# A change to a kernel

A Trainium2 kernel in Tile for eight cores. Each change is traced through the code before it is run; then its result is given, and at the end why.

## The reference

~~~python
import numpy as np
import jax
import jax.numpy as jnp
def _softmax(x, axis=-1):
    return jax.nn.softmax(x, axis=axis)
def _gelu(x):
    return jax.nn.gelu(x, approximate=True)
def _silu(x):
    return jax.nn.silu(x)
def _sigmoid(x):
    return jax.nn.sigmoid(x)
def _layernorm(x, axis=-1, eps=1e-5):
    m = jnp.mean(x, axis=axis, keepdims=True)
    v = jnp.var(x, axis=axis, keepdims=True)
    return (x - m) / jnp.sqrt(v + eps)
def _scatter_add(tgt, idx, src, axis=0):
    return tgt.at[idx].add(src)
def _segment_sum(src, seg, n):
    return jax.ops.segment_sum(src, seg, n)
kernel_name = 'mk_adj_resnorm_d1_adj_256_13a3ee'
def setup_float32(seed: int = 0):
    np.random.seed(seed)
    _w = jnp.asarray
    def _rec_inputs():
        import jax
        import jax.numpy as jnp
        _gk = jax.random.key(0)
        x = 7.22e-05 + 1 * jax.random.normal(jax.random.fold_in(_gk, 1), (8, 4096, 256), jnp.float32)
        _w = (1.0 + jnp.arange(4096, dtype=jnp.float32)) ** -0.5
        _w = _w / _w.mean()
        _pij = jnp.clip(0.00195312 * _w[:, None] * _w[None, :], 0.0, 1.0)
        _a = jax.random.uniform(jax.random.fold_in(_gk, 2), (4096, 4096)) < _pij
        _a = jnp.logical_or(_a, jnp.swapaxes(_a, -1, -2))
        _a = jnp.logical_or(_a, jnp.eye(4096, dtype=bool))
        _af = _a.astype(jnp.float32)
        _af = _af * jax.random.uniform(jax.random.fold_in(_gk, 3), (4096, 4096), jnp.float32, 0.05, 0.119748)
        adj = _af
        return x, adj
    x, adj = _rec_inputs()
    def _L0_gnn_setup():
        import jax, jax.numpy as jnp
        import numpy as np
        B, N, F_IN, F_OUT = (8, 4096, 256, 256)
        key = jax.random.key(0)
        k1, k2, k3 = jax.random.split(key, 3)
        H = jax.random.normal(k1, (B, N, F_IN), dtype=jnp.float32)
        W = jax.random.normal(k2, (F_IN, F_OUT), dtype=jnp.float32) * (1.0 / np.sqrt(F_IN))
        A = jax.random.normal(k3, (N, N), dtype=jnp.float32) * (1.414 * np.sqrt(2.0 / (N + N)))
        return {'H': H, 'W': W, 'A': A}
    _L0_gnn_all = _L0_gnn_setup()
    _L0_gnn_in = {k: v for k, v in _L0_gnn_all.items() if k in ('W', )}
    del _L0_gnn_all
    return {
        "x": x,
        "adj": adj,
        "L0_gnn_W": _L0_gnn_in["W"],
    }
def reference_float32(x, adj, L0_gnn_W):
    import jax
    import jax.numpy as jnp
    def _L0_gnn_ref(H, W, A):
        import jax, jax.numpy as jnp
        import numpy as np
        B, N, F_IN, F_OUT = (8, 4096, 256, 256)
        HW = jnp.einsum('bnf,fo->bno', H, W)
        A_norm = jax.nn.relu((A + A.T) * 0.5)
        D = jnp.sum(A_norm, axis=1)
        D_safe = jnp.where(D > 0, D, 1.0)
        d_inv_sqrt = jnp.where(D > 0, D_safe ** (-0.5), 0.0)
        DAD = d_inv_sqrt[:, None] * A_norm * d_inv_sqrt[None, :]
        L_norm = jnp.eye(N, dtype=H.dtype) - DAD
        out = jnp.einsum('nm,bmo->bno', L_norm, HW)
        return jax.nn.relu(out)
    x = _layernorm(x + _L0_gnn_ref(x, L0_gnn_W, adj), axis=-1)
    return x
def setup_inputs():
    return {k: jnp.asarray(v).astype(jnp.bfloat16) for k, v in setup_float32(0).items()}
def reference(**inputs):
    out = reference_float32(**{k: v.astype(jnp.float32) for k, v in inputs.items()})
    return jax.tree.map(lambda v: v.astype(jnp.bfloat16), out)
~~~

## The kernel

This version passes the check below.

~~~python
from concourse import bass, mybir
from concourse.libnrt import PhysicalAddress, get_dma_mask_from_physical, logical_to_physical_core_id
from concourse.masks import make_identity
ACT = mybir.ActivationFunctionType
ALU = mybir.AluOpType
F32 = mybir.dt.float32
BF16 = mybir.dt.bfloat16
B, N, F = 8, 4096, 256
P = 128
G = 8
SL = N // G
J = SL // P
BP = B // 2
GROUPS = [list(range(8))]
def input_shard_spec():
    return {"x": (None, ("core_a", "core_b", "hbm"), None)}
def kernel(tc, ins, outs):
    nc = tc.nc
    x, adj, w, out = ins["x"], ins["adj"], ins["L0_gnn_W"], outs[0]
    pid = nc.partition_id()
    from contextlib import ExitStack, contextmanager
    with ExitStack() as ctx:
        const = ctx.enter_context(tc.tile_pool(name="const", bufs=1))
        big = ctx.enter_context(tc.tile_pool(name="big", bufs=1))
        ident = const.tile([P, P], BF16, name="ident")
        make_identity(nc, ident[:])
        wt = const.tile([P, 2, F], BF16, name="wt")
        nc.sync.dma_start(out=wt[:], in_=w.rearrange("(c p) o -> p c o", p=P))
        xo = big.tile([P, B, J, F], BF16, name="xo")
        def load_x(bp):
            nc.sync.dma_start(
                out=xo[:, 2 * bp:2 * bp + 2].rearrange("p b j f -> p b (j f)"),
                in_=x[2 * bp:2 * bp + 2].rearrange("b (p j) f -> p b (j f)", j=J),
            )
        load_x(0)
        load_x(1)
        eps = const.tile([P, 1], F32, name="eps")
        nc.vector.memset(eps[:], 1e-5)
        warm = const.tile([P, 1], F32, name="warm")
        nc.scalar.activation(warm[:], eps[:], ACT.Sqrt)
        ones = const.tile([P, J], BF16, name="ones")
        nc.vector.memset(ones[:], 1.0)
        zeros = const.tile([P, P], BF16, name="zeros")
        nc.vector.memset(zeros[:], 0.0)
        S = big.tile([P, G * J, SL], BF16, name="S")
        hown = [big.tile([P, J, 2 * F], BF16, name=f"hown{bp}") for bp in range(BP)]
        blk = [big.tile([P, 2, G, 2 * F], BF16, name=f"blk{n}") for n in range(4)]
        S1 = big.tile([P, G, 2, 2 * P], BF16, name="S1")
        S2 = big.tile([P, G, 2, 2 * P], BF16, name="S2")
        S4 = big.tile([P, G, 2, 2 * P], BF16, name="S4")
        Sv = S[:].rearrange("p (g j) n -> p g j n", g=G)
        A11, A12 = Sv[:, :, 0:2, 0:2 * P], Sv[:, :, 2:4, 0:2 * P]
        A21, A22 = Sv[:, :, 0:2, 2 * P:4 * P], Sv[:, :, 2:4, 2 * P:4 * P]
        def row_combos(g):
            nc.vector.tensor_tensor(out=S1[:, g], in0=A21[:, g], in1=A22[:, g], op=ALU.add)
            nc.vector.tensor_tensor(out=S2[:, g], in0=S1[:, g], in1=A11[:, g], op=ALU.subtract)
            nc.vector.tensor_tensor(out=S4[:, g], in0=A12[:, g], in1=S2[:, g], op=ALU.subtract)
            nc.vector.tensor_tensor(out=A21[:, g], in0=A11[:, g], in1=A21[:, g], op=ALU.subtract)
        hsp = ctx.enter_context(tc.tile_pool(name="hsp", bufs=4))
        slab = ctx.enter_context(tc.tile_pool(name="slab", bufs=8))
        dsum = const.tile([P, J], F32, name="dsum")
        dinv = const.tile([P, J], F32, name="dinv")
        dneg = const.tile([P, J], F32, name="dneg")
        def project(bp, pools):
            xtp, pst, psa = pools
            for j2 in range(J // 2):
                xt = xtp.tile([P, 2, 2, 2, P], BF16, name="xt")
                for jj in range(2):
                    pt = pst.tile([P, 2, 2, P], BF16, name="pt")
                    for b in range(2):
                        for c in range(2):
                            nc.tensor.transpose(
                                pt[:, b, c],
                                xo[:, 2 * bp + b, 2 * j2 + jj, c * P:(c + 1) * P],
                                ident[:])
                    nc.scalar.copy(xt[:, jj], pt[:])
                for jj in range(2):
                    ph = psa.tile([P, 2 * F], F32, name="pa")
                    for b in range(2):
                        for c in range(2):
                            nc.tensor.matmul(
                                ph[:, b * F:(b + 1) * F], lhsT=xt[:, jj, b, c],
                                rhs=wt[:, c], start=c == 0, stop=c == 1)
                    if jj:
                        nc.vector.tensor_copy(hown[bp][:, 2 * j2 + jj], ph[:])
                    else:
                        nc.scalar.copy(hown[bp][:, 2 * j2 + jj], ph[:])
        psm0 = ctx.enter_context(tc.tile_pool(name="psm0", bufs=1, space=bass.MemoryType.PSUM))
        with ExitStack() as st:
            stage = st.enter_context(tc.tile_pool(name="stage", bufs=4, reuse_waits="tile"))
            xtp = st.enter_context(tc.tile_pool(name="xtp", reuse_waits="tile", bufs=2))
            pst = st.enter_context(tc.tile_pool(name="pst", reuse_waits="tile", bufs=2, space=bass.MemoryType.PSUM))
            psa = st.enter_context(tc.tile_pool(name="psa", reuse_waits="tile", bufs=3, space=bass.MemoryType.PSUM))
            psd = st.enter_context(tc.tile_pool(name="psd", reuse_waits="tile", bufs=1, space=bass.MemoryType.PSUM))
            pools = (xtp, pst, psa)
            arow = adj[bass.ds(pid * SL, SL), :].rearrange("(p i) (g m) -> g p i m", i=J, g=G)
            acol = adj[:, bass.ds(pid * SL, SL)].rearrange("(g p j) n -> g p j n", g=G, j=J)
            ars, acs = [], []
            with tc.manual_schedule(engines={mybir.EngineType.SP}):
                for g in range(G):
                    ar = stage.tile([P, J, SL], BF16, name="ar")
                    ac = stage.tile([P, J, SL], BF16, name="ac")
                    nc.sync.dma_start(out=ac[:], in_=acol[g])
                    nc.sync.dma_start(out=ar[:], in_=arow[g])
                    ars.append(ar)
                    acs.append(ac)
                load_x(2)
                load_x(3)
            dps = psd.tile([P, J], F32, name="dps")
            nc.tensor.matmul(dps[:], lhsT=zeros[:], rhs=ones[:], start=True, stop=False)
            def degree(k):
                for i in range(J):
                    nc.tensor.matmul(dps[:, i:i + 1], lhsT=S[:, k, i * P:(i + 1) * P], rhs=ones[:, 0:1],
                                     start=False, stop=k == G * J - 1 and i == J - 1)
            LAG = 3
            project(0, pools)
            project(1, pools)
            for g in range(G):
                for j in range(J):
                    pa = psa.tile([P, SL], F32, name="pa")
                    nc.tensor.matmul(pa[:], lhsT=ident[:],
                                     rhs=acs[g][:, j].rearrange("m (p i) -> m i p", i=J),
                                     start=True, stop=False)
                    for i in range(J):
                        nc.tensor.matmul(
                            pa[:, i * P:(i + 1) * P],
                            lhsT=ars[g][:, i].rearrange("n (p j) -> n j p", j=J)[:, j],
                            rhs=ident[:], start=False, stop=i == J - 1)
                    k = g * J + j
                    if j < 3:
                        nc.scalar.activation(S[:, k], pa[:], ACT.Relu)
                    else:
                        nc.vector.tensor_scalar(S[:, k], pa[:], 0.0, None, op0=ALU.max)
                    if k >= LAG:
                        degree(k - LAG)
                if g:
                    row_combos(g - 1)
            for k in range(G * J - LAG, G * J):
                degree(k)
            def gather(quads):
                with tc.collective(replica_groups=GROUPS, shared_outs=[t[:] for _, _, t in quads],
                                   sems=2 * len(quads)) as cc:
                    incs = []
                    for q, (bp, half, t) in enumerate(quads):
                        for jj in range(2):
                            j = 2 * half + jj
                            hs = hsp.tile([P, 2 * F], BF16, name="hs")
                            nc.vector.tensor_scalar(hs[:], hown[bp][:, j], dinv[:, j:j + 1], None,
                                                    op0=ALU.mult)
                            incs.append(cc.remote_dma_broadcast_einops(
                                t[:, jj], hs[:], remote_sem=cc.sems[2 * q + jj],
                                repeat="R p f -> S p R f"))
                    for q, (bp, half, t) in enumerate(quads):
                        for jj in range(2):
                            cc.wait_inc(cc.sems[2 * q + jj], incs[2 * q + jj], acquire=[t[:, jj]])
            with tc.high_priority():
                nc.vector.tensor_copy(dsum[:], dps[:])
                nc.vector.scalar_tensor_tensor(dsum[:], dsum[:], 0.0, dsum[:], op0=ALU.is_le, op1=ALU.add)
                nc.vector.reciprocal(dsum[:], dsum[:])
                nc.scalar.activation(dinv[:], dsum[:], ACT.Sqrt)
                gather([(0, 0, blk[0]), (0, 1, blk[1]), (1, 0, blk[2]), (1, 1, blk[3])])
            nc.vector.tensor_scalar(dneg[:], dinv[:], -1.0, None, op0=ALU.mult)
            row_combos(G - 1)
            project(2, pools)
            project(3, pools)
        late = ctx.enter_context(tc.tile_pool(name="late", bufs=1))
        work = ctx.enter_context(tc.tile_pool(name="work", bufs=3))
        small = ctx.enter_context(tc.tile_pool(name="small", bufs=4))
        psm = ctx.enter_context(tc.tile_pool(name="psm", bufs=6, space=bass.MemoryType.PSUM))
        X = late.tile([P, 2, G, 2 * F], BF16, name="X")
        FULL = (0, 2 * F)
        def product(a, t, pool, by_half=False, parts=((0, FULL), (1, FULL))):
            tiles = [pool.tile([P, 2 * F], F32, name=f"pm{n}" if pool is psm0 else "pm") for n in range(len(parts))]
            steps = [(n, jj) for n in range(len(parts)) for jj in range(2)]
            if by_half:
                steps.sort(key=lambda s: s[1])
            for n, jj in steps:
                i, (lo, hi) = parts[n]
                for g in range(G):
                    nc.tensor.matmul(
                        tiles[n][:, lo:hi], lhsT=a[:, g, jj, i * P:(i + 1) * P], rhs=t[:, jj, g, lo:hi],
                        start=jj == 0 and g == 0, stop=jj == 1 and g == G - 1)
            return tiles
        def combine(dst, a, b, op, *halves):
            for jj, gh in halves:
                s = slice(gh * G // 2, (gh + 1) * G // 2)
                nc.vector.tensor_tensor(out=dst[:, jj, s], in0=a[:, jj, s], in1=b[:, jj, s], op=op)
        def scaled_add(dst, pm, row, add):
            nc.vector.scalar_tensor_tensor(dst, pm, dneg[:, row:row + 1], add, op0=ALU.mult, op1=ALU.add)
        class Piece:
            def __init__(self, pm, row, add, bp, bs, on_act=True):
                self.pm, self.row, self.add, self.bp, self.bs = pm, row, add, bp, bs
                self.on_act = on_act
                nb = self.nb = len(bs)
                c = slice(bs[0] * F, (bs[-1] + 1) * F)
                self.y = y = work.tile([P, 2, F], F32, name="y")
                self.o = slab.tile([P, nb, F], BF16, name="o")
                self.rs = rs = small.tile([P, 2], F32, name="rs")
                scaled_add(y[:, :nb].rearrange("p b f -> p (b f)"), pm[:, c], row, add[:, c])
                if on_act:
                    self.mu = mu = small.tile([P, 2], F32, name="mu")
                    sq = small.tile([P, 2], F32, name="sq")
                    for b in range(nb):
                        nc.vector.scalar_tensor_tensor(
                            y[:, b], y[:, b], 0.0, xo[:, 2 * bp + bs[b], row],
                            op0=ALU.max, op1=ALU.add, accum_out=mu[:, b:b + 1])
                    nc.vector.tensor_scalar(mu[:, :nb], mu[:, :nb], -1.0 / F, None, op0=ALU.mult)
                    for b in range(nb):
                        nc.scalar.activation(self.o[:, b], y[:, b], ACT.Square, bias=mu[:, b:b + 1],
                                             accum_out=sq[:, b:b + 1])
                    nc.scalar.activation(rs[:, :nb], sq[:, :nb], ACT.Sqrt, bias=eps[:], scale=1.0 / F)
                    return
                nc.vector.scalar_tensor_tensor(
                    y[:, :nb], y[:, :nb], 0.0, xo[:, 2 * bp + bs[0]:2 * bp + bs[-1] + 1, row],
                    op0=ALU.max, op1=ALU.add)
                st = small.tile([P, 2, 6], F32, name="st")
                self.mv = mv = small.tile([P, 2, 2], F32, name="mv")
                for b in range(nb):
                    nc.vector.bn_stats(st[:, b], y[:, b])
                for b in range(nb):
                    nc.vector.bn_aggr(mv[:, b], st[:, b])
                nc.scalar.activation(rs[:, :nb], mv[:, :nb, 1], ACT.Sqrt, bias=eps[:])
            def normalise(self):
                nb, rs, o, y = self.nb, self.rs, self.o, self.y
                nc.vector.reciprocal(rs[:, :nb], rs[:, :nb])
                if not self.on_act:
                    for b in range(nb):
                        nc.vector.tensor_scalar(o[:, b], y[:, b], self.mv[:, b, 0:1], rs[:, b:b + 1],
                                                op0=ALU.subtract, op1=ALU.mult)
                    return
                ms = small.tile([P, 2], F32, name="ms")
                nc.vector.tensor_tensor(out=ms[:, :nb], in0=self.mu[:, :nb], in1=rs[:, :nb], op=ALU.mult)
                for b in range(nb):
                    nc.scalar.activation(o[:, b], y[:, b], ACT.Identity, bias=ms[:, b:b + 1], scale=rs[:, b:b + 1])
        names = iter(range(100))
        @contextmanager
        def outputs(shapes, room=None):
            if room is None:
                lands = [nc.dram_tensor(f"land{next(names)}", [G, P, nb, F], BF16) for nb in shapes]
                shared = [t[:] for t in lands]
                lands = [t[:].rearrange("r p b f -> p r b f") for t in lands]
            else:
                flat = room[:].rearrange("p j g o -> p (j g o)")
                ends = [sum(shapes[:n]) * G * F for n in range(len(shapes) + 1)]
                lands = [flat[:, lo:hi].rearrange("p (r b f) -> p r b f", r=G, f=F)
                         for lo, hi in zip(ends, ends[1:])]
                shared = [flat[:, :ends[-1]]]
            with tc.collective(replica_groups=GROUPS, shared_outs=shared, sems=len(lands),
                               stream="out", alternate_barrier_sems=True) as cc:
                yield cc, iter(zip(lands, cc.sems)), room is None
        def send(target, piece):
            o, row, bp, bs = piece.o, piece.row, piece.bp, piece.bs
            cc, free, in_dram = target
            slots, sem = next(free)
            for arm in tc.SwitchCoreId([mybir.EngineType.Pool], n=256):
                rank = arm.logical % 8
                if rank == 0:
                    cc.wait_entry_barrier(synchronizes=[slots])
                    total = 0
                    for r in range(1, 8):
                        src = logical_to_physical_core_id(arm.logical + r, arm.node_id_4, trn_type="TRN2")
                        total += bin(get_dma_mask_from_physical(src, arm.pa.phys)).count("1")
                    cc.wait_inc(sem, total, acquire=[slots[:, 1:G]])
                else:
                    dst = logical_to_physical_core_id(arm.logical - rank, arm.node_id_4, trn_type="TRN2")
                    pa = PhysicalAddress.from_phys(dst)
                    cc.remote_dma(
                        slots[:, rank].rearrange("p b f -> p (b f)"), o[:].rearrange("p b f -> p (b f)"),
                        remote_sem=sem, pid=pa.pnc, routing_id=pa.rid,
                        dma_engine_mask=get_dma_mask_from_physical(arm.pa.phys, dst))
            dst = out[2 * bp + bs[0]:2 * bp + bs[-1] + 1].rearrange("b (q i) f -> q b i f", i=J)[:, :, row]
            nc.sync.dma_start(out=dst[:P], in_=o[:], cond=pid == 0)
            if in_dram:
                nc.sync.dma_start(out=dst[P:], in_=slots[:, 1:G].rearrange("p r b f -> (r p) b f"), cond=pid == 0)
            else:
                for n in range(len(bs)):
                    nc.sync.dma_start(out=dst[P:, n].rearrange("(r p) f -> p r f", p=P), in_=slots[:, 1:G, n],
                                      cond=pid == 0)
        both = (0, 1)
        ALL = ((0, 0), (0, 1), (1, 0), (1, 1))
        def absorb(pm, i, *qs):
            for q, row in qs:
                scaled_add(q[i][:], pm[i][:], row + i, q[i][:])
        def unit(u):
            L, R = 2 * u, 2 * u + 1
            B11, B21, B12, B22, T = (blk[0], blk[1], blk[2], blk[3], X) if u == 0 else (blk[0], blk[3], X, blk[2], blk[1])
            Q11, Q12, Q21, Q22 = [[late.tile([P, 2 * F], F32, name=f"q{n}{i}") for i in range(2)] for n in range(4)]
            room = lambda t: None if u == 0 else t
            P1 = product(A11, B11, psm0, by_half=u == 0)
            for i in range(2):
                scaled_add(Q11[i][:], P1[i][:], i, hown[L][:, i])
                scaled_add(Q12[i][:], P1[i][:], i, hown[R][:, i])
                scaled_add(Q21[i][:], P1[i][:], 2 + i, hown[L][:, 2 + i])
                scaled_add(Q22[i][:], P1[i][:], 2 + i, hown[R][:, 2 + i])
            P2 = product(A12, B21, psm)
            combine(T, B12, B11, ALU.subtract, *ALL[:2])
            c0 = Piece(P2[0], 0, Q11[0], L, both)
            combine(T, B12, B11, ALU.subtract, *ALL[2:])
            c0.normalise()
            c1 = Piece(P2[1], 1, Q11[1], L, both)
            with outputs((2, 2), room(B11)) as target:
                send(target, c0)
                c1.normalise()
                send(target, c1)
            P5 = product(S1, T, psm)
            combine(B12, B22, B12, ALU.subtract, *ALL[:2])
            absorb(P5, 0, (Q22, 2), (Q12, 0))
            combine(B12, B22, B12, ALU.subtract, *ALL[2:])
            absorb(P5, 1, (Q22, 2), (Q12, 0))
            P3 = product(S4, B22, psm)
            combine(T, B22, T, ALU.subtract, *ALL)
            absorb(P3, 0, (Q12, 0))
            if u == 0:
                gather([(2, 0, B11), (2, 1, B22)])
            combine(B21, B21, T, ALU.subtract, *ALL[:3])
            absorb(P3, 1, (Q12, 0))
            combine(B21, B21, T, ALU.subtract, *ALL[3:])
            P6 = product(S2, T, psm)
            c0 = Piece(P6[0], 0, Q12[0], R, both)
            absorb(P6, 0, (Q22, 2), (Q21, 2))
            c0.normalise()
            c1 = Piece(P6[1], 1, Q12[1], R, both)
            absorb(P6, 1, (Q22, 2), (Q21, 2))
            with outputs((2, 2), room(B22)) as target:
                send(target, c0)
                c1.normalise()
                send(target, c1)
            P7 = product(A21, B12, psm)
            c0 = Piece(P7[0], 2, Q22[0], R, both)
            absorb(P7, 0, (Q21, 2))
            c0.normalise()
            c1 = Piece(P7[1], 3, Q22[1], R, both)
            absorb(P7, 1, (Q21, 2))
            if u == 0:
                c1.normalise()
                gather([(3, 0, T), (3, 1, B12)])
                P4 = product(A22, B21, psm)
                d0 = Piece(P4[0], 2, Q21[0], L, both)
                d0.normalise()
                d1 = Piece(P4[1], 3, Q21[1], L, both)
                d1.normalise()
                with outputs((2, 2, 2, 2)) as target:
                    for piece in (c0, c1, d0, d1):
                        send(target, piece)
            else:
                with outputs((2, 2), T) as target:
                    send(target, c0)
                    c1.normalise()
                    send(target, c1)
                P4 = product(A22, B21, psm, parts=((0, FULL), (1, (0, F)), (1, (F, 2 * F))))
                with outputs((2, 1, 1), B12) as target:
                    d0 = Piece(P4[0], 2, Q21[0], L, both, on_act=False)
                    d0.normalise()
                    send(target, d0)
                    d1 = Piece(P4[1], 3, Q21[1], L, (0,), on_act=False)
                    d1.normalise()
                    send(target, d1)
                    d2 = Piece(P4[2], 3, Q21[1], L, (1,), on_act=False)
                    d2.normalise()
                    send(target, d2)
        with tc.manual_schedule(engines={mybir.EngineType.DVE}):
            unit(0)
            unit(1)
~~~

## The check

Each version is built for the chip and then run in the instruction-level simulator with its race detector on. The run must end, and the outputs must be finite and agree with the reference within bounds. A version can fail by a data race, a semaphore race, a deadlock, NaN or inf, wrong values, a read of memory that it has not written, or a refusal by the build. The simulator fills memory that was never written with NaN and refuses most reads of bytes that still belong to an earlier tile. Tile gives a tile its slot at its first write; tiles of one tag take their slots in the order in which the code first writes them, while other ready work may be reordered; a deadlock over slots is found when the kernel is built.

## Change 1, to the kernel above

~~~diff
--- before.py
+++ after.py
@@ -56,39 +56,42 @@
             nc.vector.tensor_tensor(out=S2[:, g], in0=S1[:, g], in1=A11[:, g], op=ALU.subtract)
             nc.vector.tensor_tensor(out=S4[:, g], in0=A12[:, g], in1=S2[:, g], op=ALU.subtract)
             nc.vector.tensor_tensor(out=A21[:, g], in0=A11[:, g], in1=A21[:, g], op=ALU.subtract)
-        hsp = ctx.enter_context(tc.tile_pool(name="hsp", bufs=4))
-        slab = ctx.enter_context(tc.tile_pool(name="slab", bufs=8))
+        hsp = ctx.enter_context(tc.tile_pool(name="hsp", bufs=8))
+        slab = ctx.enter_context(tc.tile_pool(name="slab", bufs=6))
         dsum = const.tile([P, J], F32, name="dsum")
         dinv = const.tile([P, J], F32, name="dinv")
         dneg = const.tile([P, J], F32, name="dneg")
-        def project(bp, pools):
+        def project(bps, pools, dve_share):
             xtp, pst, psa = pools
-            for j2 in range(J // 2):
-                xt = xtp.tile([P, 2, 2, 2, P], BF16, name="xt")
-                for jj in range(2):
-                    pt = pst.tile([P, 2, 2, P], BF16, name="pt")
-                    for b in range(2):
-                        for c in range(2):
-                            nc.tensor.transpose(
-                                pt[:, b, c],
-                                xo[:, 2 * bp + b, 2 * j2 + jj, c * P:(c + 1) * P],
-                                ident[:])
-                    nc.scalar.copy(xt[:, jj], pt[:])
-                for jj in range(2):
-                    ph = psa.tile([P, 2 * F], F32, name="pa")
-                    for b in range(2):
-                        for c in range(2):
-                            nc.tensor.matmul(
-                                ph[:, b * F:(b + 1) * F], lhsT=xt[:, jj, b, c],
-                                rhs=wt[:, c], start=c == 0, stop=c == 1)
-                    if jj:
-                        nc.vector.tensor_copy(hown[bp][:, 2 * j2 + jj], ph[:])
-                    else:
-                        nc.scalar.copy(hown[bp][:, 2 * j2 + jj], ph[:])
+            todo = [(bp, j) for bp in bps for j in range(J)]
+            xts = []
+            def turn(bp, j):
+                pt = pst.tile([P, 2, 2, P], BF16, name="pt")
+                for b in range(2):
+                    for c in range(2):
+                        nc.tensor.transpose(pt[:, b, c], xo[:, 2 * bp + b, j, c * P:(c + 1) * P], ident[:])
+                xt = xtp.tile([P, 2, 2, P], BF16, name="xt")
+                nc.scalar.copy(xt[:], pt[:])
+                xts.append(xt)
+            def multiply(n, bp, j):
+                ph = psa.tile([P, 2 * F], F32, name="pa")
+                for b in range(2):
+                    for c in range(2):
+                        nc.tensor.matmul(ph[:, b * F:(b + 1) * F], lhsT=xts[n][:, b, c],
+                                         rhs=wt[:, c], start=c == 0, stop=c == 1)
+                if n % 4 < dve_share:
+                    nc.vector.tensor_copy(hown[bp][:, j], ph[:])
+                else:
+                    nc.scalar.copy(hown[bp][:, j], ph[:])
+            for n in range(len(todo) + 2):
+                if n < len(todo):
+                    turn(*todo[n])
+                if n >= 2:
+                    multiply(n - 2, *todo[n - 2])
         psm0 = ctx.enter_context(tc.tile_pool(name="psm0", bufs=1, space=bass.MemoryType.PSUM))
         with ExitStack() as st:
             stage = st.enter_context(tc.tile_pool(name="stage", bufs=4, reuse_waits="tile"))
-            xtp = st.enter_context(tc.tile_pool(name="xtp", reuse_waits="tile", bufs=2))
+            xtp = st.enter_context(tc.tile_pool(name="xtp", reuse_waits="tile", bufs=4))
             pst = st.enter_context(tc.tile_pool(name="pst", reuse_waits="tile", bufs=2, space=bass.MemoryType.PSUM))
             psa = st.enter_context(tc.tile_pool(name="psa", reuse_waits="tile", bufs=3, space=bass.MemoryType.PSUM))
             psd = st.enter_context(tc.tile_pool(name="psd", reuse_waits="tile", bufs=1, space=bass.MemoryType.PSUM))
@@ -112,57 +115,56 @@
                 for i in range(J):
                     nc.tensor.matmul(dps[:, i:i + 1], lhsT=S[:, k, i * P:(i + 1) * P], rhs=ones[:, 0:1],
                                      start=False, stop=k == G * J - 1 and i == J - 1)
-            LAG = 3
-            project(0, pools)
-            project(1, pools)
-            for g in range(G):
-                for j in range(J):
-                    pa = psa.tile([P, SL], F32, name="pa")
-                    nc.tensor.matmul(pa[:], lhsT=ident[:],
-                                     rhs=acs[g][:, j].rearrange("m (p i) -> m i p", i=J),
-                                     start=True, stop=False)
-                    for i in range(J):
-                        nc.tensor.matmul(
-                            pa[:, i * P:(i + 1) * P],
-                            lhsT=ars[g][:, i].rearrange("n (p j) -> n j p", j=J)[:, j],
-                            rhs=ident[:], start=False, stop=i == J - 1)
-                    k = g * J + j
-                    if j < 3:
-                        nc.scalar.activation(S[:, k], pa[:], ACT.Relu)
-                    else:
-                        nc.vector.tensor_scalar(S[:, k], pa[:], 0.0, None, op0=ALU.max)
-                    if k >= LAG:
-                        degree(k - LAG)
-                if g:
-                    row_combos(g - 1)
-            for k in range(G * J - LAG, G * J):
-                degree(k)
-            def gather(quads):
-                with tc.collective(replica_groups=GROUPS, shared_outs=[t[:] for _, _, t in quads],
-                                   sems=2 * len(quads)) as cc:
-                    incs = []
-                    for q, (bp, half, t) in enumerate(quads):
-                        for jj in range(2):
-                            j = 2 * half + jj
-                            hs = hsp.tile([P, 2 * F], BF16, name="hs")
-                            nc.vector.tensor_scalar(hs[:], hown[bp][:, j], dinv[:, j:j + 1], None,
-                                                    op0=ALU.mult)
-                            incs.append(cc.remote_dma_broadcast_einops(
-                                t[:, jj], hs[:], remote_sem=cc.sems[2 * q + jj],
-                                repeat="R p f -> S p R f"))
-                    for q, (bp, half, t) in enumerate(quads):
-                        for jj in range(2):
-                            cc.wait_inc(cc.sems[2 * q + jj], incs[2 * q + jj], acquire=[t[:, jj]])
-            with tc.high_priority():
-                nc.vector.tensor_copy(dsum[:], dps[:])
-                nc.vector.scalar_tensor_tensor(dsum[:], dsum[:], 0.0, dsum[:], op0=ALU.is_le, op1=ALU.add)
-                nc.vector.reciprocal(dsum[:], dsum[:])
-                nc.scalar.activation(dinv[:], dsum[:], ACT.Sqrt)
-                gather([(0, 0, blk[0]), (0, 1, blk[1]), (1, 0, blk[2]), (1, 1, blk[3])])
-            nc.vector.tensor_scalar(dneg[:], dinv[:], -1.0, None, op0=ALU.mult)
-            row_combos(G - 1)
-            project(2, pools)
-            project(3, pools)
+            with tc.manual_schedule(engines={mybir.EngineType.DVE}):
+                LAG = 3
+                project((0, 1), pools, 4)
+                for g in range(G):
+                    for j in range(J):
+                        pa = psa.tile([P, SL], F32, name="pa")
+                        nc.tensor.matmul(pa[:], lhsT=ident[:],
+                                         rhs=acs[g][:, j].rearrange("m (p i) -> m i p", i=J),
+                                         start=True, stop=False)
+                        for i in range(J):
+                            nc.tensor.matmul(
+                                pa[:, i * P:(i + 1) * P],
+                                lhsT=ars[g][:, i].rearrange("n (p j) -> n j p", j=J)[:, j],
+                                rhs=ident[:], start=False, stop=i == J - 1)
+                        k = g * J + j
+                        if j < 3:
+                            nc.scalar.activation(S[:, k], pa[:], ACT.Relu)
+                        else:
+                            nc.vector.tensor_scalar(S[:, k], pa[:], 0.0, None, op0=ALU.max)
+                        if k >= LAG:
+                            degree(k - LAG)
+                        if g and j == 2:
+                            row_combos(g - 1)
+                for k in range(G * J - LAG, G * J):
+                    degree(k)
+                def gather(quads):
+                    with tc.collective(replica_groups=GROUPS, shared_outs=[t[:] for _, _, t in quads],
+                                       sems=2 * len(quads)) as cc:
+                        incs = []
+                        for q, (bp, half, t) in enumerate(quads):
+                            for jj in range(2):
+                                j = 2 * half + jj
+                                hs = hsp.tile([P, 2 * F], BF16, name="hs")
+                                nc.vector.tensor_scalar(hs[:], hown[bp][:, j], dinv[:, j:j + 1], None,
+                                                        op0=ALU.mult)
+                                incs.append(cc.remote_dma_broadcast_einops(
+                                    t[:, jj], hs[:], remote_sem=cc.sems[2 * q + jj],
+                                    repeat="R p f -> S p R f"))
+                        for q, (bp, half, t) in enumerate(quads):
+                            for jj in range(2):
+                                cc.wait_inc(cc.sems[2 * q + jj], incs[2 * q + jj], acquire=[t[:, jj]])
+                with tc.high_priority():
+                    nc.vector.tensor_copy(dsum[:], dps[:])
+                    nc.vector.scalar_tensor_tensor(dsum[:], dsum[:], 0.0, dsum[:], op0=ALU.is_le, op1=ALU.add)
+                    nc.vector.reciprocal(dsum[:], dsum[:])
+                    nc.scalar.activation(dinv[:], dsum[:], ACT.Sqrt)
+                    gather([(0, 0, blk[0]), (0, 1, blk[1]), (1, 0, blk[2]), (1, 1, blk[3])])
+                nc.vector.tensor_scalar(dneg[:], dinv[:], -1.0, None, op0=ALU.mult)
+                row_combos(G - 1)
+                project((2, 3), pools, 2)
         late = ctx.enter_context(tc.tile_pool(name="late", bufs=1))
         work = ctx.enter_context(tc.tile_pool(name="work", bufs=3))
         small = ctx.enter_context(tc.tile_pool(name="small", bufs=4))
~~~

### Trace

1. The hunks in order.
 - `hsp` goes from 4 to 8 buffers (tag `hs`, 1024 B each) and `slab` from 8 to 6 (tag `o`).
 - `project` takes a list of batch pairs and a `dve_share`. `xt` becomes `[P, 2, 2, P]`, one per (bp, j), and multiplies trail the transposes by two.
 - `xtp` goes from 2 to 4 buffers.
 - The main loop, `gather`, the degree tail and the second projection now sit under `manual_schedule(engines={DVE})`.
 - `row_combos(g - 1)` moves from after `j == 3` to after `j == 2`.
 - PSUM pools are untouched.

2. Space: does SBUF still fit? Bytes per partition, small tiles rounded up to 32:
 - `const`: ident 256, wt 1024, zeros 256, six small tiles 192, total 1728.
 - `big`: xo 16384, S 32768, hown 16384, blk 65536, S1/S2/S4 24576, total 155648.
 - `hsp` 8192, `slab` 6144. The lasting total is 171712.
 - Early phase: stage 2 tags × 4 × 4096 = 32768, xtp 4 × 1024 = 4096. Total 208576.
 - Late phase: X 16384, eight q tiles 16384, `work` 6144, `small` 4 × (5×32 + 64) = 896, adding 39808. Total 211520.
 
 The Trainium skill's SBUF page puts about 208 KiB within reach, so about 1,300 B remain. With `slab` still at 8 the sum would be 213568 and over. It fits, though narrowly, and hidden builder scratch would be the only way to lose it.

3. PSUM: psm0 2 banks (`pm0`, `pm1`), `pt` 1024 B in 2 banks, `pa` 3, `dps` 1, total 8. The later `psm` 6 plus 2 is also 8. Nothing grew.

4. `project((0, 1), pools, 4)`: `todo` has 8 entries, and n runs 0 to 9.
 - n=0 and n=1: turns only.
 - n=2: turn (0,2), then multiply 0 with `xts[0]`.
 - n=5: turn (1,1), then multiply 3 on (0,3).
 - n=8 and n=9: multiplies 6 and 7 on (1,2) and (1,3).
 
 Each `hown[bp][:, j]` is written once, and `xts[n]` matches `todo[n]`. The old index `xo[:, 2*bp+b, 2*j2+jj]` equals the new `xo[:, 2*bp+b, j]`. Values agree.

5. Can its slots lock? xt n needs the slot of xt n-4, whose last reader is multiply n-4, written at iteration n-2, before turn n. pt n needs pt n-2, released by the ACT copy in turn n-2. ph n needs the `pa` three back, drained by a DVE or ACT copy already written. Every wait points backwards in written order.

6. Operands of the new project: `nc.scalar.copy(xt[:], pt[:])` reads bf16 PSUM with matching shapes, and the transpose output stays in the input dtype. The two b halves of `ph` share a bank, and b=1's `start` clears that bank's written-bits. By then half b=0 has had both c matmuls, and the PSUM page says only bits are cleared, not data. Safe. With `dve_share` 4, `n % 4 < 4` always sends the copy to DVE. With 2, j=0,1 go to DVE and j=2,3 to ACT. Each `ph` has one reader.

7. Does the earlier `row_combos` destroy data `degree` still needs? It overwrites A21 of group g-1: blocks k=4(g-1) and 4(g-1)+1, columns 256 to 511, which `degree(k)` reads raw.
 - g=1, j=2: k=6, and `degree(3)` is written just before the combo. Degrees 0 to 3 are all written.
 - g=4, j=2: k=18, `degree(15)`; group 3 is blocks 12 to 15.
 - g=7, j=2: k=30, `degree(27)`; group 6 is 24 to 27.
 - Group 7: the tail runs 29, 30, 31 before the final `row_combos(G - 1)`.
 
 With LAG 3 the last block of group g-1 is reached exactly at j=2. The readers precede the writer in the trace, so Tile records the write-after-read edge.

8. Are the combo's inputs written? It reads blocks 4(g-1) to 4g-1, with j=3 drained by DVE in the previous group. They are. Inside the combo A21 is overwritten last, after S1 has read it.

9. The fixed DVE order against PE and the `pa` ring. Around g=1 DVE runs: max for S[3], combo(0), max for S[7]. Combo(0) waits for degrees 0 and 1, or up to 3 if tracking is coarser. PE reaches `degree(3)` after filling pa for k=6. That pa reuses the slot of k=3, drained by the max that DVE ran before combo(0). pa for k=7 needs k=4's slot, drained by ACT. No wait from combo(0) leads to an instruction after it on DVE. At the end, `dsum` waits for `degree(31)`, which needs S[31], whose DVE max is already ahead. The cycle does not exist.

10. `high_priority` within the manual block: its DVE instructions already stand after the loop in written order, so nothing must be pulled ahead of a producer. ACT's `dinv` Sqrt sits between `reciprocal` and the first hs write, and DVE waits for it. How the builder combines both contexts is not printed. A rank alone cannot remove dependencies.

11. Gather: the first one writes 8 hs tiles. With 8 slots, none waits for a send. The next gather writes four, reusing slots whose sends were issued in the first; the third reuses the rest. Each release is an earlier broadcast's completion. `incs[2 * q + jj]` and the sems count are unaltered. `gather` remains visible to `unit`, since a `with` block opens no Python scope.

12. `project((2, 3))` after the gather: its `pa` tiles drained by DVE wait behind the hs writes, `dneg` and `row_combos(7)`. Those need `dinv`, `hown[0..1]` and degrees 28 and 29, none of which follows these projections. `load_x(2)` and `load_x(3)` sit on SP after the stage loads, which wait for main-loop readers. No loop back.

13. Does `slab` at 6 starve? Unit 0 makes pieces 1 to 8: 1,2 sent in the first `outputs`, 3,4 in the second, 5 to 8 together in the last. At most four are unsent at once. Piece 7 takes piece 1's slot, piece 8 takes 2's, both sent two `outputs` earlier. Unit 1: piece 9 takes 3's, 11 takes 5's, 15 takes 9's, 17 takes 11's. Each prior owner's `send` is written before.

14. On core 0, o3's `out` DMA can stand on SP behind piece 2's `slots` DMA, which waits for all peers' piece 2. Peers send that without needing anything core 0 does later than its first `wait_entry_barrier`, in the first `outputs`. Piece 9 waiting on it therefore ends.

15. Weighing: values, slots and order all close. The riskiest new access is the A21 overwrite by `row_combos(g - 1)` at j=2, closed by `degree(k - LAG)` standing just above it with LAG 3. What is left is the margin of about 1,300 B and the unprinted meeting of priority and manual order. The forecast is a pass.

Verdict before the run: it passes the check (chance of passing: 84 in 100).

### Result

The version passed the check.

## Why change 1 passed

A near version gave wrong values:

~~~text
AssertionError: relative error 5.968239e-02 > 2e-2
assert 0.059682394870420145 < 0.02
~~~

From that version to this one:

~~~diff
--- before.py
+++ after.py
@@ -57,6 +57,6 @@
             nc.vector.tensor_tensor(out=S4[:, g], in0=A12[:, g], in1=S2[:, g], op=ALU.subtract)
             nc.vector.tensor_tensor(out=A21[:, g], in0=A11[:, g], in1=A21[:, g], op=ALU.subtract)
-        hsp = ctx.enter_context(tc.tile_pool(name="hsp", bufs=4))
-        slab = ctx.enter_context(tc.tile_pool(name="slab", bufs=8))
+        hsp = ctx.enter_context(tc.tile_pool(name="hsp", bufs=8))
+        slab = ctx.enter_context(tc.tile_pool(name="slab", bufs=6))
         dsum = const.tile([P, J], F32, name="dsum")
         dinv = const.tile([P, J], F32, name="dinv")
@@ -120,6 +120,4 @@
                 project((0, 1), pools, 4)
                 for g in range(G):
-                    if g:
-                        row_combos(g - 1)
                     for j in range(J):
                         pa = psa.tile([P, SL], F32, name="pa")
@@ -139,4 +137,6 @@
                         if k >= LAG:
                             degree(k - LAG)
+                        if g and j == 2:
+                            row_combos(g - 1)
                 for k in range(G * J - LAG, G * J):
                     degree(k)
~~~

The easiest place to break was the in-place write in `row_combos`: its last line overwrites `A21[:, g]`, columns 256 to 511 of blocks 4g and 4g+1 of `S`. `degree(k)` must read those columns raw.

Tile keeps the order in which conflicting accesses are written, so a read written after the overwrite legitimately sees the new data. No race is reported, only wrong numbers. This rule comes from the Tile behaviour and the code.

Here `if g and j == 2:` puts the call after `degree(k - LAG)` at k = 4g+2. With `LAG = 3`, degrees up to 4g-1 precede it. For g=1 that is `degree(3)`, while only blocks 0 and 1 are overwritten. Group 7 is combined after the tail degrees 29 to 31.

The near version called `row_combos(g - 1)` before the j loop. The last degree written by then was 4g-4. So `degree(4g-3)` came one trip later, at k = 4g, and summed A11 minus A21 for `i` = 2 and 3. Seven blocks (1, 5, up to 25) fed wrong sums into `dps`, hence `dinv`. That explains `relative error 5.968239e-02 > 2e-2`. In the original kernel the call after the j loop came when degrees up to 4g were written. The pool sizes in the first hunk do not change any value.

On a chip. No chip run of this version is shown, and a pass in the simulator leaves that open.

The trace in hindsight. The forecast was right. Step 7 decided it: it counted `degree(3)` before the combo at k=6, `degree(15)` at k=18 and `degree(27)` at k=30, which is the dependency the near version broke.

The sums of 208576 and 211520 bytes recount correctly.

Step 10 rested on a guess about how `high_priority` meets `manual_schedule`, and step 2 left open hidden builder scratch within its margin of about 1,300 bytes. The pass settles both for this build. Slots in steps 5, 11 and 13 also held.

To carry over. When a step that overwrites a tile in place is moved within a loop whose readers trail by a lag, count which trailing reads are already written at the new place; Tile preserves the written order of conflicting accesses even when it gives wrong values.
